# A change to a kernel

A Trainium2 kernel in raw Bass for eight cores. Each change is traced through the code before it is run; then its result is given, and at the end why.

## The inputs

From the reference program:

~~~python
kernel_name = 'mk_cond_resid_d2_seqx_r8_9a8d7d'
~~~

The reference program's inputs, by name, type and shape, before any split over the cores:

~~~text
x: float32 [128, 32, 256]
itok_Bx257_0_4111: int32 [128, 257]
itok_B_37_3939: int32 [128]
itok_B_0_7: int32 [128]
fside_8xS_0: float32 [8, 32]
L0_cond_Wq: float32 [256, 256]
L0_cond_Wk: float32 [128, 256]
L0_cond_Wv: float32 [128, 256]
L0_cond_Wo: float32 [256, 256]
L0_cond_q_norm_scale: float32 [32]
L0_cond_k_norm_scale: float32 [32]
L0_cond_k_blocks: float32 [4112, 4, 16, 32]
L0_cond_v_blocks: float32 [4112, 4, 16, 32]
L1_cond_weights: float32 [8, 32, 32]
~~~

## The kernel

This version passes the check below. Parts that the changes do not touch are left out, as marked.

~~~python
from contextlib import ExitStack
import concourse.bass as bass
from concourse import mybir
ALU = mybir.AluOpType
ACT = mybir.ActivationFunctionType
AX = mybir.AxisListType.X
F32 = mybir.dt.float32
BF16 = mybir.dt.bfloat16
I32 = mybir.dt.int32
P = 128
NCORES = 8
B, T, D = 128, 32, 256
OB = B // NCORES
G, M, HD = 4, 2, 32
HALF = HD // 2
GH = G * HD
ROW = 2 * GH
BLOCK, NBLK = 16, 257
CBLK = 16 * NBLK
CROWS = CBLK * BLOCK
WINDOW = 128
BT = P // T
QUADS = OB // BT
WIN = 160
REST = WIN - P
TILES = QUADS * (BT + 1)
# ... lines 27 to 30 left out
NROWS = NEW_FIRST + B * T // RUN * RUN_STEP
# ... lines 32 to 35 left out
NW = 3
JW = WINDOW // BLOCK + NW
NSUB = 8
EB = 8
NE = EB * JW
NH = OB // EB
SCALE = float(D) ** -0.5
EPS = 1e-6
BIG = 2.0 ** 100
SB = 32
CELLS = 64
BANK = 512
NTOK = B * T
# ... lines 49 to 55 left out
KV_USES = [("v", 0), ("v", 2), ("v", 4), ("v", 5), ("v", 6), ("v", 7), ("v", 8), ("v", 9), ("o", 0), ("o", 1), ("o", 2), ("o", 3)]
WEIGH_USES = [("v", 1), ("v", 3)]
def offsets(columns):
    at, n = {}, 0
    for name, width in columns:
# ... lines 61 to 70 stand in the diff
def attention_kernel(nc, ints, first, table, table_own, orders, aux, late, weights, xT, xown, rows, out):
    with ExitStack() as ctx:
        def sb(name, shape, dt=F32):
            return ctx.enter_context(nc.sbuf_tensor(name, shape, dt))
        def sem(name):
            return ctx.enter_context(nc.semaphore(name))
        def ps(name, cols):
            return ctx.enter_context(nc.psum_tensor(name, [P, cols], F32))
        xt_ps, pt_ps, o_ps, kv_ps = (ps(n, BANK) for n in ("xt_ps", "pt_ps", "o_ps", "kv_ps"))
# ... lines 80 to 86 stand in the diff
            return o_ps if ("v", p) in WEIGH_USES else kv_ps
        fst, lat = sb("fst", [P, NFIRST]), sb("lat", [P, NLATE])
        ints_sb = sb("ints_sb", [P, NINT], I32)
        tab = sb("tab", [P, NBLK], I32)
        tab_own = sb("tab_own", [P, NH, NBLK], I32)
        order_raw = sb("order_raw", [P, NORDER])
        wts, aux_sb = sb("wts", [P, NWEIGHT]), sb("aux_sb", [P, NAUX])
        scales = {w: sb(f"scale_{w}", [P, HD]) for w in "qk"}
        scales_s = {w: sb(f"scale_s_{w}", [P, HD]) for w in "qk"}
        xq = sb("xq", [P, QUADS, 2, P])
        x_res = sb("x_res", [P, QUADS, D])
        NSL = IO["subj"][0]
        slot_i, rest_i = sb("slot_i", [P, NSL], I32), sb("rest_i", [P, NSL], I32)
        slot, rest = sb("slot", [P, NSL]), sb("rest", [P, NSL])
        near = sb("near", [P, QUADS + OB])
# ... lines 102 to 108 stand in the diff
        mix = sb("mix", [P, OB, P])
        bias_own, bias = sb("bias_own", [P, QUADS, BT]), sb("bias", [P, QUADS])
        cover = sb("cover", [P, NW, BLOCK], BF16)
# ... lines 112 to 121 stand in the diff
        place = sb("place", [OB, BLOCK], I32)
        main_idx, main_slot = sb("main_idx", [P, SB], I32), sb("main_slot", [P, SB], I32)
        rest_cells = sb("rest_cells", [P, 2, SB], I32)
        rest_rows = sb("rest_rows", [P, 2, QUADS], I32)
        is_new, is_old, phase_new = sb("is_new", [P, TILES], I32), sb("is_old", [P, TILES], I32), sb("phase_new", [P, TILES])
        NT = TILES + QUADS
# ... lines 128 to 130 left out
        cc, ss = ({w: sb(f"{name}_{w}", [P, n, HD]) for w, n in (("k", TILES), ("q", QUADS))} for name in ("cc", "ss"))
        q_raw, q_sq, q_a, q_b, q_rot = (sb(n, [P, QUADS, M * GH]) for n in ("q_raw", "q_sq", "q_a", "q_b", "q_rot"))
        q_sum, q_rin = sb("q_sum", [P, QUADS * M * G]), sb("q_rin", [P, QUADS * M * G])
        qT = sb("qT", [P, QUADS, BT, M, T])
        xgT = [sb(f"xgT{i}", [P, 2, 2, P]) for i in range(2)]
        kv = sb("kv", [P, TILES, ROW])
        k_sq = sb("k_sq", [P, 2, GT, GH])
        k_a, k_b = sb("k_a", [P, GT, GH]), sb("k_b", [P, GT, GH])
        k_sum, k_rin = sb("k_sum", [P, 2, GT * G]), sb("k_rin", [P, 2, GT * G])
        kT = sb("kT", [P, QUADS, BT * WIN])
        start_a, low, last = sb("start_a", [P, QUADS]), sb("low", [P, QUADS]), sb("last", [P, QUADS])
        kept, upper = sb("kept", [P, QUADS, BLOCK]), sb("upper", [P, QUADS, REST])
        mask = sb("mask", [P, QUADS, WIN], BF16)
# ... lines 144 to 150 left out
        oT = [sb(f"oT{i}", [P, M, BT, T]) for i in range(2)]
        ob = sb("ob", [P, QUADS, D])
        def fc(name):
            return fst[:, FO[name][0]:FO[name][1]]
        def lc(name):
            return lat[:, LO[name][0]:LO[name][1]]
        wq = wts[:, WO["wq"][0]:WO["wq"][1]].rearrange("p (c n) -> p c n", c=2)
        wkv = wts[:, WO["wkv"][0]:WO["wkv"][1]].rearrange("p (c n) -> p c n", c=2)
# ... lines 159 to 165 stand in the diff
        rest_tok = rest[:, IO["tok"][0]:IO["tok"][1]]
        ints_in, fst_in, tab_in, own_in, order_in, aux_in, lat_in = (
            sem(n) for n in ("ints_in", "fst_in", "tab_in", "own_in", "order_in", "aux_in", "lat_in"))
        xq_in, wts_in, res_in = (sem(n) for n in ("xq_in", "wts_in", "res_in"))
        row_in = [sem(f"row_in{i}") for i in range(TILES)]
        out_done = sem("out_done")
# ... lines 172 to 180 stand in the diff
        sub_rdy, sub_done, mix_rdy, bias_rdy, mixed_done = (
            sem(n) for n in ("sub_rdy", "sub_done", "mix_rdy", "bias_rdy", "mixed_done"))
        q_proj, q_evac, q_sum_done, q_rin_done, q_halves, q_done, qt_ps_done, qt_done = (
            sem(n) for n in ("q_proj", "q_evac", "q_sum_done", "q_rin_done", "q_halves", "q_done", "qt_ps_done", "qt_done"))
        xt_done, kt_done, x_evac, k_evac, proj_done, sq_done, kv_evac, sum_done, halves_done, k_rin_done, rope_done = (
            sem(n) for n in ("xt_done", "kt_done", "x_evac", "k_evac", "proj_done", "sq_done", "kv_evac", "sum_done", "halves_done", "k_rin_done", "rope_done"))
        masked, half_done, s_done, min_done, exp_done, share_done, pt_done, pt_evac, pv_done = (
            sem(n) for n in ("masked", "half_done", "s_done", "min_done", "exp_done", "share_done", "pt_done", "pt_evac", "pv_done"))
        rest_turned, rest_evac, rest_done, o_evac, wo_done, ob_done = (
            sem(n) for n in ("rest_turned", "rest_evac", "rest_done", "o_evac", "wo_done", "ob_done"))
# ... lines 191 to 197 left out
        PARTS = [(k, slice(0, D), kv_ps) for k in range(QUADS - 1)]
        PARTS += [(QUADS - 1, slice(0, D // 2), kv_ps), (QUADS - 1, slice(D // 2, D), xt_ps)]
# ... lines 200 to 204 left out
            k, cols, _ = PARTS[n]
            engine.wait_ge(ob_done, n + 1)
            engine.dma_start(out[k * P:(k + 1) * P, cols], ob[:, k, cols]).then_inc(out_done, 16)
        @block.sync
# ... lines 209 to 217 stand in the diff
            for n in range(len(PARTS) - 1):
                store(sp, n)
            sp.wait_ge(out_done, 16 * len(PARTS))
        @block.gpsimd
        def _(pool):
            n_chain = [0]
            def link(ins):
# ... lines 225 to 244 stand in the diff
            pool.tensor_tensor(names[:, :, 2, :], wslot[:, :].rearrange("p (w o) -> p w o", o=1).broadcast_to([P, NW, BLOCK]),
                               cover[:, :, :], ALU.mult).then_inc(names_rdy, 1)
            def subject(c):
                pool.tensor_scalar(bias_of[:, c, :], chosen[:, c, :], ac("bias")[:, c:c + 1], None, ALU.mult)
                ins = pool.tensor_tensor(sub_of[:, c, :, :], sub_one[:, c, :].rearrange("p (b t) -> p b t", b=1).broadcast_to([P, OB, T]),
                                         chosen[:, c, :].rearrange("p (b o) -> p b o", o=1).broadcast_to([P, OB, T]), ALU.mult)
                ins.then_inc(sub_rdy, 1)
            pool.wait_ge(near_rdy, 1)
            for c in range(2):
                pool.tensor_scalar(chosen[:, c, :], subj_f, fc("scol")[:, c:c + 1], None, ALU.is_equal)
# ... lines 255 to 265 stand in the diff
                if i % 2 == 0 and i >= 8:
                    pool.wait_ge(x_evac, i // 2 - 3)
                pool.indirect_dma_start(kv[:, i, :], None, rows, bass.IndirectOffsetOnAxis(ap=idx, axis=0),
                                        bounds_check=NROWS - 1, oob_is_err=False).then_inc(row_in[i], 16)
# ... lines 270 to 273 left out
            for k in range(0, QUADS, 2):
                quarter_rows(k)
                pool.wait_ge(rest_rdy, BT)
                for n in (k, k + 1):
                    gather_rows(REST_TILE[n], rest_rows[:, 0, n:n + 1])
                quarter_rows(k + 1)
# ... lines 280 to 287 stand in the diff
                act.wait_ge(ang_rdy, 1)
                A(sin[:, :, :], red[:, :, :], ACT.Sin)
                A(cos[:, :, :], cosarg[:, :, :], ACT.Sin, bias=fc("halfpi")).then_inc(sin_done, 1)
            def queries(h):
                act.wait_ge(q_proj, h + 1)
                t = slice(2 * h, 2 * h + 2)
                A(q_raw[:, t, :].rearrange("p t n -> p (t n)"), q_ps[h], ACT.Copy)
                A(q_sq[:, t, :].rearrange("p t n -> p (t n)"), q_ps[h], ACT.Square, scale=HD ** -0.5).then_inc(q_evac, 1)
# ... lines 296 to 302 stand in the diff
                act.wait_ge(sub_done, 1)
                act.wait_ge(mix_zeroed, 1)
                for r in range(BT):
                    part = slice(r * T, (r + 1) * T)
                    ins = A(mix[part, :, r * T:(r + 1) * T], sub_ps[part, :].rearrange("p (b t) -> p b t", b=OB), ACT.Copy)
                ins.then_inc(mix_rdy, 1)
            def evac_x(p):
# ... lines 310 to 312 left out
                A(xgT[p % 2][:, :, :, :].rearrange("p t c q -> p (t c q)"), xt_ps[:, :], ACT.Copy).then_inc(x_evac, 1)
            def squares(p):
# ... lines 315 to 319 left out
                A(k_sq[:, g % 2, at:at + 2, :], kv_bank(p)[:, :].rearrange("p (t n) -> p t n", t=2)[:, :, 0:GH], ACT.Square,
                  scale=HD ** -0.5).then_inc(sq_done, 1)
            def inverse_roots(sums, roots, done):
                A(roots, sums, ACT.Ln, bias=fc("eps")).then_inc(act_chain, 1)
                n_act[0] += 1
                act.wait_ge(act_chain, n_act[0])
                A(roots, roots, ACT.Exp, scale=-0.5).then_inc(done, 1)
# ... lines 327 to 333 left out
            def evac_q():
                for k in range(QUADS):
                    act.wait_ge(qt_ps_done, k // 2 + 1)
                    A(qT[:, k, :, :, :].rearrange("p j m t -> p m j t"),
                      qT_ps[k // 2][:, k % 2 * M * P:(k % 2 + 1) * M * P].rearrange("p (m j t) -> p m j t", m=M, j=BT), ACT.Copy,
                      scale=-SCALE).then_inc(qt_done, 1)
            def evac_k(g):
                act.wait_ge(kt_done, g + 1)
                t0, t1 = GROUPS[g]
                if t1 - t0 == BT:
                    k = MAIN_TILE.index(t0)
                    ins = A(kT[:, k, :].rearrange("p (j n) -> p j n", n=WIN)[:, :, 0:P], xt_ps[:, :].rearrange("p (j n) -> p j n", n=P), ACT.Copy)
                else:
                    k = REST_TILE.index(t0)
                    ins = A(kT[:, k:k + 2, :].rearrange("p k (j n) -> p k j n", n=WIN)[:, :, :, P:WIN],
                            xt_ps[:, 0:2 * P].rearrange("p (k j n) -> p k j n", k=2, n=REST), ACT.Copy)
                ins.then_inc(k_evac, 1)
            def exps(b):
# ... lines 352 to 355 left out
                for m in range(M):
                    ins = A(prob[k % 2][:, m, j * WIN:(j + 1) * WIN], score_bank(b % 4)[:, m * WIN:(m + 1) * WIN], ACT.Exp,
                            bias=nmax[b // 2 % 2][:, b % 2, m:m + 1], scale=-1.0, accum_out=rsum[k % 2][:, j, m:m + 1])
                ins.then_inc(exp_done, 1)
            def evac_p(b):
# ... lines 361 to 363 left out
                A(pT[b % 2][:, :, :].rearrange("p m q -> p (m q)"), pt_ps[:, 0:M * P], ACT.Copy).then_inc(pt_evac, 1)
            def evac_rest(k):
# ... lines 366 to 370 left out
                for j in range(BT):
                    part = slice(j * REST, (j + 1) * REST)
                    ins = A(pT_rest[part, j, :, :].rearrange("p m q -> p (m q)"), pt_ps[part, M * P:2 * M * P], ACT.Copy)
                ins.then_inc(rest_evac, 1)
            def evac_o(k):
                act.wait_ge(rest_done, k + 1)
                if k >= 2:
                    act.wait_ge(wo_done, k - 1)
# ... lines 379 to 386 stand in the diff
            sines()
            masks()
            squares(0)
            evac_x(1)
# ... lines 391 to 463 left out
            store(act, QUADS)
        @block.vector
        def _(dve):
            n_chain = [0]
            def link(ins):
                n_chain[0] += 1
# ... lines 470 to 476 stand in the diff
                link(V.tensor_tensor(a, pos[:, :].rearrange("p (t o) -> p t o", o=1).broadcast_to(shape),
                                     fc("inv").rearrange("p (o d) -> p o d", o=1).broadcast_to(shape), ALU.mult))
                link(V.tensor_scalar(n_turns, a, INV2PI, MAGIC, ALU.mult, ALU.add))
                link(V.tensor_scalar(n_turns, n_turns, MAGIC, None, ALU.subtract))
                for c in TWO_PI:
                    link(V.scalar_tensor_tensor(r, n_turns, -c, a if c == TWO_PI[0] else r, ALU.mult, ALU.add))
# ... lines 483 to 488 stand in the diff
            V.tensor_copy(slot[:, :], slot_i[:, :])
# ... lines 490 to 521 stand in the diff
                ins = V.scalar_tensor_tensor(
# ... lines 523 to 533 stand in the diff
                ins = V.scalar_tensor_tensor(
                    value[:, w, :, :], lost_ps[:, w * BLOCK:(w + 1) * BLOCK].rearrange("p (a o) -> p a o", a=1).broadcast_to([P, 3, BLOCK]),
                    0.0, names[:, w, :, :], ALU.is_equal, ALU.mult)
            ins.then_inc(value_rdy, 1)
# ... lines 538 to 544 stand in the diff
            dve.wait_ge(pool_zeroed, 2)
            def plane(a):
                return found_ps[:, a * CELLS:(a + 1) * CELLS]
            V.tensor_copy(new_row[:, :], plane(0))
            link(V.tensor_copy(cells[:, 1, :], plane(2)))
            link(V.tensor_tensor(new_row[:, :], new_row[:, :], plane(1), ALU.add))
            link(V.tensor_tensor(cells[:, 0, :], new_row[:, :], old_row[:, :], ALU.max))
            link(V.copy_predicated(cells[0:OB, :, 0:BLOCK], place[:, :].rearrange("p (a o) -> p a o", a=1).broadcast_to([OB, 2, BLOCK]),
                                   cells[0:OB, :, 2 * BLOCK:3 * BLOCK]))
# ... lines 554 to 556 left out
            link(ins)
# ... lines 558 to 560 left out
            link(V.transpose(main_slot[:, :], cells[:, 1, 0:SB]))
# ... lines 562 to 573 left out
            V.tensor_scalar(new_0, idx_0, float(NEW_FIRST), None, ALU.is_ge)
            V.tensor_scalar(new_1, idx_1, float(NEW_FIRST), None, ALU.is_ge)
            link(V.tensor_scalar(new_r, of_rest(rest_rows[:, 0, :]), float(NEW_FIRST), None, ALU.is_ge))
            V.tensor_scalar(pos[:, TILES:NT], tok_p, fc("tcol"), None, ALU.add)
            link(V.tensor_scalar(phase_new[:, :], is_new[:, :], fc("phase"), None, ALU.mult))
            V.tensor_scalar(is_old[:, :], is_new[:, :], 0, None, ALU.is_equal)
# ... lines 580 to 582 left out
            V.scalar_tensor_tensor(pos_0, slot_0, float(BLOCK), ph_0, ALU.mult, ALU.add)
            V.scalar_tensor_tensor(pos_1, slot_1, float(BLOCK), ph_1, ALU.mult, ALU.add)
            link(V.scalar_tensor_tensor(pos_r, of_rest(rest_rows[:, 1, :]), float(BLOCK), ph_r, ALU.mult, ALU.add))
            angles()
            def query_sums():
                dve.wait_ge(q_evac, 2)
                V.tensor_reduce(q_sum[:, :], q_sq[:, :, :].rearrange("p t (h d) -> p (t h) d", d=HD), AX, ALU.add).then_inc(q_sum_done, 1)
            def bounds():
                V.tensor_scalar(start_a[:, :], rest_tok, fc("tcol"), float(T - 1), ALU.add, ALU.subtract)
                link(V.tensor_scalar(low[:, :], tok_p, -1.0, float(WINDOW - 1), ALU.mult, ALU.add))
                link(V.scalar_tensor_tensor(low[:, :], low[:, :], fc("tcol"), rest_tok, ALU.max, ALU.add))
                V.tensor_scalar(low[:, :], low[:, :], 1.0, BIG, ALU.add, ALU.mult).then_inc(low_rdy, 1)
# ... lines 595 to 601 stand in the diff
            def kept_mask():
                dve.wait_ge(mask_rdy, QUADS + 1)
                V.tensor_tensor(mask[:, :, 0:BLOCK], mask[:, :, 0:BLOCK], kept[:, :, :], ALU.mult).then_inc(mask_kept, 1)
            def own_bias():
                dve.wait_ge(sub_done, 1)
                link(V.tensor_tensor(bias_own[:, :, :], bias_ps[:, 0:OB].rearrange("p (k j) -> p k j", j=BT),
                                     fc("own").rearrange("p (k j) -> p k j", k=1).broadcast_to([P, QUADS, BT]), ALU.mult))
                V.tensor_reduce(bias[:, :], bias_own[:, :, :], AX, ALU.add).then_inc(bias_rdy, 1)
            def scale_tables():
                dve.wait_ge(lat_in, 16)
                for w in "qk":
                    ins = V.tensor_scalar(scales[w][:, :], lc("scale_" + w), 1.0, None, ALU.add)
                link(ins)
                for w in "qk":
                    V.tensor_scalar(scales_s[w][:, 0:HALF], scales[w][:, HALF:HD], -1.0, None, ALU.mult)
                    ins = V.tensor_copy(scales_s[w][:, HALF:HD], scales[w][:, 0:HALF])
                link(ins)
            def tables(w, first, n):
                for dest, src, sc in ((cc[w], cos, scales[w]), (ss[w], sin, scales_s[w])):
                    ins = V.tensor_tensor(dest[:, :, :].rearrange("p t (h d) -> p t h d", h=2),
                                          src[:, first:first + n, :].rearrange("p t (h d) -> p t h d", h=1).broadcast_to([P, n, 2, HALF]),
                                          sc[:, :].rearrange("p (t h d) -> p t h d", t=1, h=2).broadcast_to([P, n, 2, HALF]), ALU.mult)
                return ins
            def rope_tables():
                dve.wait_ge(sin_done, 1)
                tables("q", TILES, QUADS)
                link(tables("k", 0, TILES))
                link(V.copy_predicated(cc["k"][:, :, :], is_old[:, :].rearrange("p (t o) -> p t o", o=1).broadcast_to([P, TILES, HD]),
                                       ones[:, 0:HD].rearrange("p (t d) -> p t d", t=1).broadcast_to([P, TILES, HD])))
# ... lines 631 to 638 left out
            def query_halves():
                halves(q_b[:, :, :], q_raw[:, :, :], ss["q"], M * G, QUADS)
                V.tensor_tensor(
                    q_a[:, :, :].rearrange("p t (h d) -> p t h d", d=HD), q_raw[:, :, :].rearrange("p t (h d) -> p t h d", d=HD),
                    cc["q"][:, :, :].rearrange("p t (o d) -> p t o d", o=1).broadcast_to([P, QUADS, M * G, HD]), ALU.mult).then_inc(q_halves, 1)
# ... lines 644 to 655 left out
            def group_halves(g):
# ... lines 657 to 659 left out
                V.tensor_reduce(k_sum[:, k, 0:n * G], k_sq[:, k, 0:n, :].rearrange("p t (h d) -> p (t h) d", d=HD), AX, ALU.add).then_inc(sum_done, 1)
# ... lines 661 to 695 left out
            def result(n):
# ... lines 697 to 699 left out
                V.tensor_scalar(ob[:, k, cols], projected(n), bias[:, k:k + 1], None, ALU.add).then_inc(ob_done, 1)
# ... lines 701 to 760 left out
        def _(pe):
            mm, tr = nc.tensor.matmul, nc.tensor.transpose
            def queries(h):
                for t in (2 * h, 2 * h + 1):
                    for ch in range(2):
                        ins = mm(q_ps[h][:, (t % 2) * 256:(t % 2 + 1) * 256], xq[:, t, ch, :], wq[:, ch, :], start=(ch == 0), stop=(ch == 1))
# ... lines 767 to 775 left out
                    what, n = uses[at - 1]
                    pe.wait_ge(kv_evac if what == "v" else ob_done, n + 1)
            def turn_x(p):
                free_turn(("x", p))
# ... lines 780 to 786 stand in the diff
                free_bank(WEIGH_USES if ("v", p) in WEIGH_USES else KV_USES, ("v", p))
                for t in range(2):
                    for ch in range(2):
                        ins = mm(kv_bank(p)[:, t * ROW:(t + 1) * ROW], xgT[p % 2][:, t, ch, :], wkv[:, ch, :], start=(ch == 0), stop=(ch == 1))
                ins.then_inc(proj_done, 1)
            def turn_k(g):
# ... lines 793 to 806 stand in the diff
                pe.wait_ge(old_rdy, 1)
                for c in range(2):
                    mm(sub_ps, ac("same"), sub_of[:, c, :, :].rearrange("p b t -> p (b t)"), start=(c == 0), stop=(c == 1))
                for c in range(2):
                    ins = mm(bias_ps[:, 0:OB], ac("same"), bias_of[:, c, :], start=(c == 0), stop=(c == 1))
                ins.then_inc(sub_done, 1)
            def mix_x(n):
                k, cols, bank = PARTS[n]
# ... lines 815 to 817 left out
                if bank is xt_ps:
# ... lines 819 to 821 left out
                for j in range(BT):
                    part = slice(j * T, (j + 1) * T)
                    ins = mm(projected(n)[part, :], mix[part, BT * k + j, part], x_res[part, k, cols], start=True, stop=False)
                ins.then_inc(mixed_done, 1)
            def masks(u):
# ... lines 827 to 831 left out
                elif u == 1:
                    pe.wait_ge(q_evac, 2)
                    pe.wait_ge(qt_done, QUADS)
                else:
                    pe.wait_ge(exp_done, 2 * u - 2)
                for b in (2 * u, 2 * u + 1):
                    k, j = batch_of(b)
                    mm(score_bank(b % 4)[:, 0:M * WIN], one_hot[:, j, :], mask[:, k, :].rearrange("p (m s) -> p m s", m=1).broadcast_to([P, M, WIN]),
# ... lines 840 to 848 left out
            def first_scores(u):
                pe.wait_ge(k_evac, keys_of(u // 2))
                if u == 0:
                    pe.wait_ge(qt_done, QUADS)
# ... lines 853 to 858 left out
            def turn_p(b):
# ... lines 860 to 867 left out
                for m in range(M):
                    ins = mm(pt_ps[:, m * P:(m + 1) * P], prob[k % 2][:, m, j * WIN:j * WIN + P], share[:, b % (2 * BT), m, :], start=True, stop=True)
                ins.then_inc(pt_done, 1)
            def turn_rest(k):
                pe.wait_ge(pt_evac, BT * (k + 1))
                for m in range(M):
                    for j in range(BT):
                        ins = mm(pt_ps[j * REST:(j + 1) * REST, (M + m) * P:(M + m + 1) * P], prob[k % 2][:, m, j * WIN + P:(j + 1) * WIN],
                                 share[:, (BT * k + j) % (2 * BT), m, :], start=True, stop=True)
                ins.then_inc(rest_turned, 1)
            def weigh(b):
# ... lines 879 to 884 left out
                for g in range(G):
                    ins = mm(o_ps[g * HD:(g + 1) * HD, j * M * T:(j + 1) * M * T], kv[:, MAIN_TILE[k] + j, GH + g * HD:GH + (g + 1) * HD],
                             pT[b % 2][:, g // 2, g % 2 * M * T:(g % 2 + 1) * M * T], start=(j == 0), stop=False)
                ins.then_inc(pv_done, 1)
            def weigh_rest(k):
                pe.wait_ge(rest_evac, k + 1)
                for g in range(G):
                    ins = mm(o_ps[g * HD:(g + 1) * HD, 0:BT * M * T], kv[:, REST_TILE[k], GH + g * HD:GH + (g + 1) * HD],
                             pT_rest[:, :, g // 2, g % 2 * M * T:(g % 2 + 1) * M * T], start=False, stop=True)
                ins.then_inc(rest_done, 1)
            def out_proj(n):
                k, cols, _ = PARTS[n]
                pe.wait_ge(o_evac, k + 1)
                pe.wait_ge(mixed_done, MIXED.index(n) + 1)
                for m in range(M):
                    ins = mm(projected(n), oT[k % 2][:, m, :, :].rearrange("p b t -> p (b t)"), wo[:, m, cols], start=False, stop=(m == M - 1))
# ... lines 901 to 921 stand in the diff
            at_block = {j: divmod(j, 2) for j in range(JW - NW)} | {JW - 3: (1, 2), JW - 2: (1, 3), JW - 1: (0, 2)}
            for j, (c, q) in at_block.items():
                for w in range(NW):
                    ins = mm(planes[c * SB:c * SB + OB, :, q * BLOCK:(q + 1) * BLOCK], match[:, w, j, :],
                             value[:, w, :, :].rearrange("p a o -> p (a o)"), start=(w == 0), stop=(w == NW - 1))
# ... lines 927 to 932 stand in the diff
            pe.wait_ge(match_rdy, 1)
            subjects()
            turn_x(0)
            project(0)
# ... lines 937 to 1035 left out
def host_constants(q_scale, k_scale, wo, wsub, fside):
    import numpy as np
    p = np.arange(P)
    e = np.arange(P)
    j_of = e // EB
    group_c = np.where(j_of < 8, j_of // 2, np.where(j_of < 10, 1, 0))
    group_q = np.where(j_of < 8, j_of % 2, np.where(j_of == 9, 3, 2))
    def bits(a):
# ... lines 1044 to 1051 stand in the diff
        "target": np.stack([SB * group_c + EB * h + e % EB for h in range(NH)], axis=1),
        "group": group_q[:, None],
        "run_at": (RUN_STEP * (RUN_FIRST + p * T // RUN))[:, None],
        "run_in": (p * T % RUN)[:, None],
        "inv": np.tile(np.float32(1) / np.power(np.float32(10000), np.arange(HALF, dtype=np.float32) / np.float32(HALF)), (P, 1)),
        "halfpi": np.full((P, 1), HALF_PI),
        "eps": np.full((P, 1), EPS),
        "scol": p[:, None] // T + BT * np.arange(2)[None, :],
        "own": (p // T)[:, None] == np.arange(BT)[None, :],
    }
    x = {
# ... lines 1063 to 1069 stand in the diff
        "scale_k": np.tile(k_scale, (P, 1)),
        "one_hot": bits(p[:, None, None] == (T * np.arange(BT)[:, None] + np.arange(P)[None, :] % T)[None, :, :]).reshape(P, BT * P // 2),
        "wo": wo,
    }
    d = np.arange(2 * NW - 1)[:, None]
    order = np.where(d < NW - 1, np.arange(P)[None, :] <= p[:, None, None], np.arange(P)[None, :] < p[:, None, None])
    def joined(d, at):
        return np.ascontiguousarray(np.concatenate([np.asarray(d[n], np.float32) for n in at], axis=1))
    return joined(f, FO), joined(x, AO), joined(u, LO), np.ascontiguousarray(bits(order).reshape(P, NORDER))
def build(nc, arrays):
    args = [nc.dram_tensor(f"in_{name}", shape, dt, kind="ExternalInput").ap() for name, shape, dt in arrays]
    out = nc.dram_tensor("out", (OB * T, D), F32, kind="ExternalOutput").ap()
    attention_kernel(nc, *args, out)
def kernel(x, itok_Bx257_0_4111, itok_B_37_3939, itok_B_0_7, fside_8xS_0, L0_cond_Wq, L0_cond_Wk, L0_cond_Wv,
           L0_cond_Wo, L0_cond_q_norm_scale, L0_cond_k_norm_scale, L0_cond_k_blocks, L0_cond_v_blocks,
           L1_cond_weights):
    import numpy as np
    import concourse.bacc as bacc
    from concourse.bass_utils import run_bass_kernel_spmd as run
    a = np.asarray
    xf = a(x).reshape(B * T, D)
    rows = np.zeros((NROWS, ROW), np.float32)
    rows[:CROWS, :GH] = a(L0_cond_k_blocks).transpose(0, 2, 1, 3).reshape(CROWS, GH)
    rows[:CROWS, GH:] = a(L0_cond_v_blocks).transpose(0, 2, 1, 3).reshape(CROWS, GH)
    for r in range(NTOK // RUN):
        rows[NEW_FIRST + r * RUN_STEP:NEW_FIRST + r * RUN_STEP + RUN] = xf[r * RUN:(r + 1) * RUN]
    wq = a(L0_cond_Wq).reshape(G, M, HD, D).transpose(1, 0, 2, 3).reshape(M * GH, D).T
    wo = a(L0_cond_Wo).reshape(D, G, M, HD).transpose(2, 1, 3, 0).reshape(M * GH, D)
    first, aux, late, orders = host_constants(a(L0_cond_q_norm_scale), a(L0_cond_k_norm_scale),
                                              wo.reshape(M, P, D).transpose(1, 0, 2).reshape(P, M * D), a(L1_cond_weights), a(fside_8xS_0))
    wkv = np.concatenate([a(L0_cond_Wk), a(L0_cond_Wv)], axis=0).T
    shared = {
        "table": a(itok_Bx257_0_4111), "first": first, "orders": orders, "aux": aux, "late": late,
        "weights": np.concatenate([w.reshape(2, P, ROW).transpose(1, 0, 2).reshape(P, 2 * ROW) for w in (wq, wkv)], axis=1),
# ... lines 1104 to 1109 left out
    for core in range(NCORES):
# ... lines 1111 to 1114 left out
        ints[:NE, IO["entry"][0]:IO["entry"][1]] = np.tile(po.reshape(NH, EB).T, (JW, 1))
# ... lines 1116 to 1118 left out
        mine = dict(shared, ints=ints, xown=xo.reshape(QUADS, P, D).transpose(1, 0, 2), xT=xo.reshape(QUADS, P, 2, P).transpose(3, 0, 2, 1),
                    table_own=np.tile(shared["table"][own].reshape(NH, EB, NBLK).transpose(1, 0, 2), (JW, 1, 1)))
# ... lines 1121 to 1125 left out
~~~

## The check

Each version is built for the chip and then run in the instruction-level simulator with its race detector on. The run must end, and the outputs must be finite and agree with the reference within bounds. A version can fail by a data race, a semaphore race, a deadlock, NaN or inf, wrong values, a read of memory that it has not written, or a refusal by the build. The simulator fills memory that was never written with NaN and refuses most reads of bytes that still belong to an earlier tile. The race detector takes semaphore waits and drains, with what follows from them, as order. Queue order serves between TensorE's matmuls and transposes, except in the row-tile case below; on another engine it does not order a compute instruction's write after an earlier compute instruction's read, whatever the distance. It also counts as data races, when nothing orders them, two engines on one PSUM bank and 32-partition quadrant, reads included; two matmuls from different row tiles of one tiling mode into one bank and quadrant; and two Pool instructions in which different Q7 cores both read or both write the same 16 partitions, the cores being counted from each operand's start partition. A wait on an engine's compute instruction covers its earlier compute instructions. Most reads of SBUF or PSUM bytes last written under another tensor's name are refused, padding included.

## Change 1, to the kernel above

~~~diff
--- before.py
+++ after.py
@@ -61,10 +61,10 @@
         at[name] = (n, n + width)
         n += width
     return at, n
-FO, NFIRST = offsets([("iota", NBLK), ("pcol", 1), ("jcol", 1), ("tcol", 1), ("phase", 1), ("target", NH), ("group", 1), ("run_at", 1),
+FO, NFIRST = offsets([("jcol", 1), ("tcol", 1), ("phase", 1), ("target", NH), ("group", 1), ("run_at", 1),
                       ("run_in", 1), ("inv", HALF), ("halfpi", 1), ("eps", 1), ("scol", 2), ("own", BT)])
 LO, NLATE = offsets([("scale_q", HD), ("scale_k", HD), ("one_hot", BT * P // 2), ("wo", M * D)])
-AO, NAUX = offsets([("wsub", 2 * T), ("bias", 2), ("same", P), ("ident", P)])
+AO, NAUX = offsets([("wsub", 2 * T), ("bias", 2), ("same", P)])
 WO, NWEIGHT = offsets([("wq", 2 * M * GH), ("wkv", 2 * ROW)])
 NORDER = (2 * NW - 1) * P // 2
 IO, NINT = offsets([("all", 1), ("entry", NH), ("own", 1), ("tok", QUADS), ("subj", OB)])
@@ -80,7 +80,7 @@
         s_ps = ps("s_ps", 4 * BANK)
         def score_bank(i):
             return s_ps[:, i * BANK:(i + 1) * BANK]
-        ids_ps, eid_ps, lost_ps, found_ps = score_bank(0), score_bank(1), o_ps, pt_ps
+        ids_ps, eid_ps, far_ps, own_ps, lost_ps, found_ps = (*(score_bank(i) for i in range(4)), o_ps, pt_ps)
         q_ps, qT_ps = (score_bank(2), score_bank(3)), (pt_ps, score_bank(2))
         sub_ps, bias_ps = score_bank(0), score_bank(1)
         def kv_bank(p):
@@ -102,7 +102,6 @@
         wslot, eslot = sb("wslot", [P, NW]), sb("eslot", [NE, NH])
         wid, eid = sb("wid", [P, NW]), sb("eid", [NE, NH])
         junk = sb("junk", [P, NW + NH, NBLK])
-        diag_w, diag_e = sb("diag_w", [P, NW, P]), sb("diag_e", [NE, NH, NE])
         target, diag_g = sb("target", [NE, NH, P]), sb("diag_g", [NE, NH, CELLS // BLOCK])
         chosen, sub_one = sb("chosen", [P, 2, OB]), sb("sub_one", [P, 2, T])
         sub_of, bias_of = sb("sub_of", [P, 2, OB, T]), sb("bias_of", [P, 2, OB])
@@ -112,10 +111,11 @@
         in_run = sb("in_run", [P, NW * BLOCK])
         names = sb("names", [P, NW, 3, BLOCK])
         ones = sb("ones", [P, P])
-        nothing = sb("nothing", [P, BANK], BF16)
+        nothing = sb("nothing", [P, 3 * CELLS], BF16)
+        iota, apart, ident = sb("iota", [P, NBLK]), sb("apart", [P, P]), sb("ident", [P, P])
         later = sb("later", [P, NW, NW, P], BF16)
         match = sb("match", [P, NW, JW, OB], BF16)
-        near_ids = sb("near_ids", [P, NH * NE])
+        near_far = sb("near_far", [P, NH * NE])
         value = sb("value", [P, NW, 3, BLOCK], BF16)
         old_row, new_row = sb("old_row", [P, CELLS]), sb("new_row", [P, CELLS])
         cells = sb("cells", [P, 2, CELLS], I32)
@@ -159,7 +159,6 @@
         wo = lc("wo").rearrange("p (m d) -> p m d", m=M)
         def ac(name):
             return aux_sb[:, AO[name][0]:AO[name][1]]
-        ident = ac("ident")
         one_hot = lc("one_hot").bitcast(BF16).rearrange("p (j q) -> p j q", j=BT)
         order = order_raw[:, :].bitcast(BF16).rearrange("p (w b) -> p w b", b=P)
         tok_p, subj_f = near[:, 0:QUADS], near[:, QUADS:QUADS + OB]
@@ -172,9 +171,9 @@
         chain, act_chain, pool_chain, pool_zeroed, mix_zeroed, rest_zeroed = (
             sem(n) for n in ("chain", "act_chain", "pool_chain", "pool_zeroed", "mix_zeroed", "rest_zeroed"))
         near_rdy, target_rdy, wslot_rdy, cover_rdy, names_rdy = (sem(n) for n in ("near_rdy", "target_rdy", "wslot_rdy", "cover_rdy", "names_rdy"))
-        diag_rdy, ids_done, later_rdy, lost_done = (sem(n) for n in ("diag_rdy", "ids_done", "later_rdy", "lost_done"))
-        near_ids_rdy, match_rdy, value_rdy, old_rdy, found_done = (
-            sem(n) for n in ("near_ids_rdy", "match_rdy", "value_rdy", "old_rdy", "found_done"))
+        iota_rdy, ident_rdy, wid_rdy, eid_rdy, group_rdy = (sem(n) for n in ("iota_rdy", "ident_rdy", "wid_rdy", "eid_rdy", "group_rdy"))
+        ids_done, near_done, own_done, later_rdy, lost_done = (sem(n) for n in ("ids_done", "near_done", "own_done", "later_rdy", "lost_done"))
+        match_rdy, value_rdy, old_rdy, found_done = (sem(n) for n in ("match_rdy", "value_rdy", "old_rdy", "found_done"))
         idx_rdy, rest_rdy = sem("idx_rdy"), sem("rest_rdy")
         low_rdy, upper_rdy, mask_rdy, mask_kept, ang_rdy, sin_done = (
             sem(n) for n in ("low_rdy", "upper_rdy", "mask_rdy", "mask_kept", "ang_rdy", "sin_done"))
@@ -209,9 +208,8 @@
         def _(sp):
             sp.dma_start(ints_sb[:, :], ints).then_inc(ints_in, 16)
             sp.dma_start(tab[:, :], table).then_inc(tab_in, 16)
-            sp.dma_start(tab_own[0:NE, :, :], table_own).then_inc(own_in, 16)
-            sp.dma_start(order_raw[:, :], orders).then_inc(order_in, 16)
             sp.dma_start(aux_sb[:, :], aux).then_inc(aux_in, 16)
+            sp.dma_start(xq[:, :, :, :], xT).then_inc(xq_in, 16)
             sp.dma_start(wts[:, :], weights).then_inc(wts_in, 16)
             sp.dma_start(lat[:, :], late).then_inc(lat_in, 16)
             sp.dma_start(x_res[:, :, :], xown).then_inc(res_in, 16)
@@ -225,20 +223,23 @@
                 n_chain[0] += 1
                 ins.then_inc(pool_chain, 1)
                 pool.wait_ge(pool_chain, n_chain[0])
+            pool.iota(apart[:, :], [[1, P]], base=0, channel_multiplier=-1, allow_small_or_imprecise_dtypes=True).then_inc(iota_rdy, 1)
+            pool.iota(iota[:, :], [[1, NBLK]], base=0, channel_multiplier=0, allow_small_or_imprecise_dtypes=True).then_inc(iota_rdy, 1)
             pool.memset(nothing[:, :], 0.0).then_inc(pool_zeroed, 1)
             pool.memset(ones[:, :], 1.0)
             pool.memset(cover[:, 1, :], 1.0)
             pool.memset(cells[:, :, :], 0).then_inc(pool_zeroed, 1)
             pool.memset(pT_rest[:, :, :, :], 0.0).then_inc(rest_zeroed, 1)
             pool.wait_ge(fst_in, 16)
+            pool.wait_ge(iota_rdy, 2)
             pool.wait_ge(wslot_rdy, 1)
-            pool.tensor_scalar(cover[:, 0, :], fc("iota")[:, 0:BLOCK], rest[:, 0:1], None, ALU.is_ge)
-            ins = pool.tensor_scalar(cover[:, 2, :], fc("iota")[:, 0:BLOCK], rest[:, 0:1], None, ALU.is_lt)
+            pool.tensor_scalar(cover[:, 0, :], iota[:, 0:BLOCK], rest[:, 0:1], None, ALU.is_ge)
+            ins = pool.tensor_scalar(cover[:, 2, :], iota[:, 0:BLOCK], rest[:, 0:1], None, ALU.is_lt)
             ins.then_inc(cover_rdy, 1)
             for h in range(NH):
-                ins = pool.tensor_scalar(target[:, h, :], fc("iota")[0:NE, 0:P], fc("target")[0:NE, h:h + 1], None, ALU.is_equal)
+                ins = pool.tensor_scalar(target[:, h, :], iota[0:NE, 0:P], fc("target")[0:NE, h:h + 1], None, ALU.is_equal)
             ins.then_inc(target_rdy, 1)
-            link(pool.tensor_scalar(in_run[:, :], fc("iota")[:, 0:NW * BLOCK], rest[:, 0:1], fc("run_in"), ALU.subtract, ALU.add))
+            link(pool.tensor_scalar(in_run[:, :], iota[:, 0:NW * BLOCK], rest[:, 0:1], fc("run_in"), ALU.subtract, ALU.add))
             pool.wait_ge(cover_rdy, 1)
             pool.tensor_scalar(names[:, :, 0, :], cover[:, :, :], fc("run_at"), None, ALU.mult)
             pool.tensor_tensor(names[:, :, 1, :], in_run[:, :].rearrange("p (w o) -> p w o", w=NW), cover[:, :, :], ALU.mult)
@@ -255,11 +256,6 @@
             pool.wait_ge(aux_in, 16)
             link(pool.tensor_tensor(sub_one[:, :, :], ac("wsub").rearrange("p (c t) -> p c t", c=2),
                                     ac("same")[:, 0:T].rearrange("p (c t) -> p c t", c=1).broadcast_to([P, 2, T]), ALU.add))
-            w = NW - 1
-            pool.wait_ge(near_ids_rdy, 1)
-            pool.tensor_scalar(match[:, w, :, :].rearrange("p j (h b) -> p h j b", h=NH),
-                               near_ids[:, :].rearrange("p (h j b) -> p h j b", h=NH, j=JW),
-                               wid[:, w:w + 1], None, ALU.is_equal).then_inc(match_rdy, 1)
             for c in range(2):
                 subject(c)
             def gather_rows(i, idx):
@@ -280,8 +276,9 @@
         @block.scalar
         def _(act):
             act.dma_start(fst[:, :], first).then_inc(fst_in, 16)
+            act.dma_start(tab_own[0:NE, :, :], table_own).then_inc(own_in, 16)
+            act.dma_start(order_raw[:, :], orders).then_inc(order_in, 16)
             nc.scalar.preload_act_table(ACT.Sin)
-            act.dma_start(xq[:, :, :, :], xT).then_inc(xq_in, 16)
             A = nc.scalar.activation
             n_act = [0]
             def sines():
@@ -296,7 +293,7 @@
             def masks():
                 act.wait_ge(low_rdy, 1)
                 for k in range(QUADS):
-                    A(mask[:, k, 0:WINDOW], fc("iota")[:, 0:WINDOW], ACT.Relu, bias=low[:, k:k + 1], scale=-BIG).then_inc(mask_rdy, 1)
+                    A(mask[:, k, 0:WINDOW], iota[:, 0:WINDOW], ACT.Relu, bias=low[:, k:k + 1], scale=-BIG).then_inc(mask_rdy, 1)
                 act.wait_ge(upper_rdy, 1)
                 A(mask[:, :, WINDOW:WIN], upper[:, :, :], ACT.Copy, scale=BIG).then_inc(mask_rdy, 1)
             def evac_mix():
@@ -379,8 +376,15 @@
                 A(oT[k % 2][:, :, :, :].rearrange("p m b t -> p b m t"), o_ps[:, 0:BT * M * T].rearrange("p (b m t) -> p b m t", b=BT, m=M), ACT.Copy)\
                     .then_inc(o_evac, 1)
             act.wait_ge(fst_in, 16)
-            act.wait_ge(ids_done, 2)
-            A(near_ids[:, :], eid_ps[:, 0:NH * NE], ACT.Copy).then_inc(near_ids_rdy, 1)
+            w = NW - 1
+            act.wait_ge(iota_rdy, 2)
+            act.wait_ge(wid_rdy, NW)
+            act.wait_ge(near_done, 1)
+            A(near_far[:, :], far_ps[:, 0:NH * NE], ACT.Square, bias=wid[:, w:w + 1], scale=-1.0).then_inc(act_chain, 1)
+            n_act[0] += 1
+            act.wait_ge(act_chain, n_act[0])
+            A(match[:, w, :, :].rearrange("p j (h b) -> p h j b", h=NH), near_far[:, :].rearrange("p (h j b) -> p h j b", h=NH, j=JW),
+              ACT.Relu, bias=1.0, scale=-1.0).then_inc(match_rdy, 1)
             queries(0)
             queries(1)
             evac_x(0)
@@ -470,7 +474,7 @@
                 ins.then_inc(chain, 1)
                 dve.wait_ge(chain, n_chain[0])
             V = nc.vector
-            iota16 = fc("iota")[:, 0:BLOCK]
+            iota16 = iota[:, 0:BLOCK]
             def angles():
                 shape = [P, NT, HALF]
                 a, n_turns, r = ang[:, :, :], turns_of[:, :, :], red[:, :, :]
@@ -483,6 +487,8 @@
                 link(V.tensor_scalar(r, r, PI_IN, -PI_IN, ALU.min, ALU.max))
                 V.scalar_tensor_tensor(cosarg[:, :, :], r, -1.0, r, ALU.mult, ALU.min).then_inc(ang_rdy, 1)
             V.memset(mix[:, :, :], 0.0).then_inc(mix_zeroed, 1)
+            dve.wait_ge(iota_rdy, 2)
+            V.tensor_scalar(ident[:, :], apart[:, :], 0.0, None, ALU.is_equal).then_inc(ident_rdy, 1)
             dve.wait_ge(ints_in, 16)
             V.tensor_scalar(slot_i[:, :], ints_sb[:, 0:NSL], 4, None, ALU.arith_shift_right)
             link(V.tensor_scalar(rest_i[:, :], ints_sb[:, 0:NSL], BLOCK - 1, None, ALU.bitwise_and))
@@ -490,32 +496,20 @@
             V.tensor_copy(near[:, :], ints_sb[:, IO["tok"][0]:NINT]).then_inc(near_rdy, 1)
             link(V.tensor_copy(rest[:, :], rest_i[:, :]))
             dve.wait_ge(fst_in, 16)
-            V.tensor_scalar(wslot[:, :], fc("iota")[:, 0:NW], slot[:, 0:1], float(NBLK - 1), ALU.add, ALU.min).then_inc(wslot_rdy, 1)
+            V.tensor_scalar(wslot[:, :], iota[:, 0:NW], slot[:, 0:1], float(NBLK - 1), ALU.add, ALU.min).then_inc(wslot_rdy, 1)
             link(V.tensor_scalar(eslot[:, :], slot[0:NE, 1:1 + NH], fc("jcol")[0:NE, :], 0.0, ALU.add, ALU.max))
             V.tensor_scalar(eslot[:, :], eslot[:, :], float(NBLK - 1), None, ALU.min)
             own = IO["own"][0]
             link(V.tensor_scalar(place[:, :], iota16[0:OB, :], rest[0:OB, own:own + 1], None, ALU.is_le))
             dve.wait_ge(tab_in, 16)
             for w in range(NW):
-                ins = V.scalar_tensor_tensor(junk[:, w, :], fc("iota"), wslot[:, w:w + 1], tab[:, :], ALU.is_equal, ALU.mult,
-                                             accum_out=wid[:, w:w + 1])
-            link(ins)
-            for w in range(NW):
-                ins = V.scalar_tensor_tensor(diag_w[:, w, :], fc("iota")[:, 0:P], fc("pcol"), wid[:, w:w + 1].broadcast_to([P, P]),
-                                             ALU.is_equal, ALU.mult)
-            ins.then_inc(diag_rdy, 1)
+                V.scalar_tensor_tensor(junk[:, w, :], iota[:, :], wslot[:, w:w + 1], tab[:, :], ALU.is_equal, ALU.mult,
+                                       accum_out=wid[:, w:w + 1]).then_inc(wid_rdy, 1)
             dve.wait_ge(own_in, 16)
             for h in range(NH):
-                ins = V.scalar_tensor_tensor(junk[0:NE, NW + h, :], fc("iota")[0:NE, :], eslot[:, h:h + 1], tab_own[0:NE, h, :],
-                                             ALU.is_equal, ALU.mult, accum_out=eid[:, h:h + 1])
-            link(ins)
-            for h in range(NH):
-                V.scalar_tensor_tensor(diag_e[:, h, :], fc("iota")[0:NE, 0:NE], fc("pcol")[0:NE, :], eid[:, h:h + 1].broadcast_to([NE, NE]),
-                                       ALU.is_equal, ALU.mult)
-            for h in range(NH):
-                ins = V.scalar_tensor_tensor(diag_g[:, h, :], fc("iota")[0:NE, 0:CELLS // BLOCK], fc("group")[0:NE, :],
-                                             eid[:, h:h + 1].broadcast_to([NE, CELLS // BLOCK]), ALU.is_equal, ALU.mult)
-            ins.then_inc(diag_rdy, 1)
+                V.scalar_tensor_tensor(junk[0:NE, NW + h, :], iota[0:NE, :], eslot[:, h:h + 1], tab_own[0:NE, h, :],
+                                       ALU.is_equal, ALU.mult, accum_out=eid[:, h:h + 1]).then_inc(eid_rdy, 1)
+            dve.wait_ge(wid_rdy, NW)
             dve.wait_ge(ids_done, 1)
             dve.wait_ge(order_in, 16)
             for w in range(NW):
@@ -523,11 +517,16 @@
                     later[:, w, :, :].rearrange("p w b -> p (w b)"), ids_ps[:, 0:NW * P], wid[:, w:w + 1],
                     order[:, NW - 1 - w:2 * NW - 1 - w, :].rearrange("p w b -> p (w b)"), ALU.is_equal, ALU.mult)
             ins.then_inc(later_rdy, 1)
-            dve.wait_ge(near_ids_rdy, 1)
+            dve.wait_ge(near_done, 1)
             for w in range(NW - 1):
                 V.tensor_scalar(match[:, w, :, :].rearrange("p j (h b) -> p h j b", h=NH),
                                 eid_ps[:, 0:NH * NE].rearrange("p (h j b) -> p h j b", h=NH, j=JW),
                                 wid[:, w:w + 1], None, ALU.is_equal)
+            dve.wait_ge(eid_rdy, NH)
+            for h in range(NH):
+                ins = V.scalar_tensor_tensor(diag_g[:, h, :], iota[0:NE, 0:CELLS // BLOCK], fc("group")[0:NE, :],
+                                             eid[:, h:h + 1].broadcast_to([NE, CELLS // BLOCK]), ALU.is_equal, ALU.mult)
+            ins.then_inc(group_rdy, 1)
             dve.wait_ge(lost_done, 1)
             dve.wait_ge(names_rdy, 1)
             for w in range(NW):
@@ -538,7 +537,8 @@
             def f4(a):
                 return a.rearrange("p (q o) -> p q o", o=BLOCK)
             NQ = CELLS // BLOCK
-            V.scalar_tensor_tensor(f4(old_row[:, :]), eid_ps[:, 256:256 + NQ].rearrange("p (q o) -> p q o", o=1).broadcast_to([P, NQ, BLOCK]),
+            dve.wait_ge(own_done, 1)
+            V.scalar_tensor_tensor(f4(old_row[:, :]), own_ps[:, 0:NQ].rearrange("p (q o) -> p q o", o=1).broadcast_to([P, NQ, BLOCK]),
                                    float(BLOCK), iota16.rearrange("p (q o) -> p q o", q=1).broadcast_to([P, NQ, BLOCK]), ALU.mult, ALU.add)\
                 .then_inc(old_rdy, 1)
             dve.wait_ge(found_done, 1)
@@ -595,7 +595,7 @@
                 def bc(a, n):
                     return a.rearrange("p (k o) -> p k o", o=1).broadcast_to([P, QUADS, n])
                 def io(n):
-                    return fc("iota")[:, 0:n].rearrange("p (k o) -> p k o", k=1).broadcast_to([P, QUADS, n])
+                    return iota[:, 0:n].rearrange("p (k o) -> p k o", k=1).broadcast_to([P, QUADS, n])
                 V.tensor_tensor(kept[:, :, :], io(BLOCK), bc(start_a[:, :], BLOCK), ALU.is_ge)
                 link(V.tensor_scalar(last[:, :], start_a[:, :], float(T), None, ALU.add))
                 V.tensor_tensor(upper[:, :, :], io(REST), bc(last[:, :], REST), ALU.is_ge).then_inc(upper_rdy, 1)
@@ -780,7 +780,7 @@
                 for t in range(2):
                     pe.wait_ge(row_in[2 * p + t], 16)
                     for ch in range(2):
-                        ins = tr(xt_ps[:, (t * 2 + ch) * P:(t * 2 + ch + 1) * P], kv[:, 2 * p + t, ch * P:(ch + 1) * P], ident)
+                        ins = tr(xt_ps[:, (t * 2 + ch) * P:(t * 2 + ch + 1) * P], kv[:, 2 * p + t, ch * P:(ch + 1) * P], ident[:, :])
                 ins.then_inc(xt_done, 1)
             def project(p):
                 pe.wait_ge(x_evac, p + 1)
@@ -793,14 +793,14 @@
                 pe.wait_ge(rope_done, g + 1)
                 free_turn(("k", g))
                 for n, i in enumerate(range(*GROUPS[g])):
-                    ins = tr(xt_ps[:, n * P:(n + 1) * P], kv[:, i, 0:GH], ident)
+                    ins = tr(xt_ps[:, n * P:(n + 1) * P], kv[:, i, 0:GH], ident[:, :])
                 ins.then_inc(kt_done, 1)
             def turn_q():
                 pe.wait_ge(q_done, 1)
                 for h in range(2):
                     for t in (2 * h, 2 * h + 1):
                         for m in range(M):
-                            ins = tr(qT_ps[h][:, ((t % 2) * M + m) * P:((t % 2) * M + m + 1) * P], q_rot[:, t, m * GH:(m + 1) * GH], ident)
+                            ins = tr(qT_ps[h][:, ((t % 2) * M + m) * P:((t % 2) * M + m + 1) * P], q_rot[:, t, m * GH:(m + 1) * GH], ident[:, :])
                     ins.then_inc(qt_ps_done, 1)
             def subjects():
                 pe.wait_ge(sub_rdy, 2)
@@ -901,21 +901,28 @@
                 ins.then_inc(wo_done, 1)
             pe.wait_ge(pool_zeroed, 1)
             mm(found_ps[:, 0:3 * CELLS], nothing[:, 0:P], nothing[:, 0:3 * CELLS], start=True, stop=True)
-            pe.wait_ge(diag_rdy, 1)
-            pe.wait_ge(pool_zeroed, 2)
-            mm(ids_ps[:, 0:NW * P], ones[:, :], diag_w[:, :, :].rearrange("p w b -> p (w b)"), start=True, stop=True).then_inc(ids_done, 1)
-            pe.wait_ge(diag_rdy, 2)
-            mm(eid_ps[:, 0:NH * NE], ones[0:NE, :], diag_e[:, :, :].rearrange("p h e -> p (h e)"), start=True, stop=True)
-            pe.wait_ge(target_rdy, 1)
+            pe.wait_ge(ident_rdy, 1)
+            for w in range(NW):
+                pe.wait_ge(wid_rdy, w + 1)
+                ins = mm(ids_ps[:, w * P:(w + 1) * P], wid[:, w:w + 1].broadcast_to([P, P]), ident[:, :], start=True, stop=True)
+            ins.then_inc(ids_done, 1)
             for h in range(NH):
-                ins = mm(eid_ps[:, 256:256 + CELLS // BLOCK], target[:, h, :], diag_g[:, h, :], start=(h == 0), stop=(h == NH - 1))
-            ins.then_inc(ids_done, 1)
+                pe.wait_ge(eid_rdy, h + 1)
+                for bank in (far_ps, eid_ps):
+                    ins = mm(bank[:, h * NE:(h + 1) * NE], eid[:, h:h + 1].broadcast_to([NE, P]), ident[0:NE, 0:NE], start=True, stop=True)
+            ins.then_inc(near_done, 1)
             pe.wait_ge(later_rdy, 1)
             pe.wait_ge(cover_rdy, 1)
             for w in range(NW):
                 for w2 in range(NW):
                     ins = mm(lost_ps[:, w * BLOCK:(w + 1) * BLOCK], later[:, w2, w, :], cover[:, w2, :], start=(w2 == 0), stop=(w2 == NW - 1))
             ins.then_inc(lost_done, 1)
+            pe.wait_ge(group_rdy, 1)
+            pe.wait_ge(target_rdy, 1)
+            for h in range(NH):
+                ins = mm(own_ps[:, 0:CELLS // BLOCK], target[:, h, :], diag_g[:, h, :], start=(h == 0), stop=(h == NH - 1))
+            ins.then_inc(own_done, 1)
+            pe.wait_ge(pool_zeroed, 2)
             pe.wait_ge(value_rdy, 1)
             pe.wait_ge(match_rdy, 1)
             planes = found_ps[:, 0:3 * CELLS].rearrange("p (a n) -> p a n", a=3)
@@ -927,6 +934,7 @@
             ins.then_inc(found_done, 1)
             pe.wait_ge(xq_in, 16)
             pe.wait_ge(wts_in, 16)
+            pe.wait_ge(old_rdy, 1)
             for h in range(2):
                 queries(h)
             pe.wait_ge(aux_in, 16)
@@ -1044,8 +1052,6 @@
         f = np.ascontiguousarray(a, np.float32)
         return (f.view(np.uint32) >> 16).astype(np.uint16).view(np.float32)
     f = {
-        "iota": np.tile(np.arange(NBLK), (P, 1)),
-        "pcol": p[:, None],
         "jcol": (p // EB - WINDOW // BLOCK)[:, None],
         "tcol": (p % T)[:, None],
         "phase": (p % BLOCK)[:, None],
@@ -1063,7 +1069,6 @@
         "wsub": wsub.reshape(2, P, T).transpose(1, 0, 2).reshape(P, 2 * T),
         "bias": fside.reshape(2, P).T,
         "same": (p % T)[:, None] == (p % T)[None, :],
-        "ident": np.eye(P),
     }
     u = {
         "scale_q": np.tile(q_scale, (P, 1)),
~~~

### Trace

**1. Hunks in order.**
- Offsets: `iota` and `pcol` leave `first`; `ident` leaves `aux`.
- PSUM names: `far_ps` is score bank 2 and `own_ps` is score bank 3. `ids_ps` and `eid_ps` stay in banks 0 and 1, `lost_ps` is `o_ps`, `found_ps` is `pt_ps`.
- SBUF: `diag_w`, `diag_e` and `near_ids` go. `iota`, `apart`, `ident` and `near_far` come. `nothing` shrinks from 512 to 192 columns.
- Semaphores: `diag_rdy` and `near_ids_rdy` go. `iota_rdy`, `ident_rdy`, `wid_rdy`, `eid_rdy`, `group_rdy`, `near_done` and `own_done` come.
- SP and ACT: the loads `tab_own` and `order_raw` move to ACT, `xq` to SP.
- Pool: two `iota` instructions are added, the comparisons read the `iota` tensor, and the match for w=2 is removed.
- ACT: Square and Relu compute the match for w=2; `masks` reads `iota`.
- DVE: makes `ident`, signals each `wid` and `eid` column, makes `diag_g` later, reads `own_ps`.
- PE: broadcast columns times `ident` replace ones times diagonals; `own_ps` is written after `lost_ps`; waits move.
- Host: the dict entries go.

**2. Offsets and host.** `joined(f, FO)` and `joined(x, AO)` walk the names of the dictionaries FO and AO. The names removed from FO (`iota`, `pcol`) and AO (`ident`) are the entries removed from `f` and `x`. The printed readers of `fc("iota")` and `fc("pcol")` are all rewritten or deleted, and `ident` is now `ident[:, :]` at three transposes. SBUF per partition: added 257·4 + 512 + 512 = 2052 bytes; removed 1536 for `diag_w`, 704 for `diag_e`, 640 for `nothing`, 258·4 from `fst` and 512 from `aux_sb`. The total falls.

**3. `nothing`.** The printed reads are `nothing[:, 0:P]` and `nothing[:, 0:3 * CELLS]`, with 3·64 = 192 columns, and P = 128 fits. PE waits `pool_zeroed` 1, which the memset of `nothing` raises. Any use in left-out PE lines cannot be judged from here.

**4. Who writes `iota`, `apart` and `ident`?** Pool writes both tensors, each with an increment, and every first reader waits for 2: Pool itself before `cover`, DVE before `ident`, ACT before its Square and therefore before `masks`. The Pool reader of `iota[0:NE, 0:P]` starts at partition 0 like the writer, and the wait stands between them anyway, which the Trainium skill's GPSIMD reference demands where cores differ. Values: `apart` is column minus partition, so equality with 0 gives the identity. `ident_rdy` is raised once and PE waits for 1 before its first read. Row 0 of `iota` runs 0 to 256 on each partition, as the host table did. Later transposes come after that same PE wait.

**5. `wid` and `eid` publication.** The DVE loop raises `wid_rdy` to 1, 2, 3. PE waits `w + 1`: 1 for column 0, 2 for column 1, 3 for column 2. Only DVE raises it, in order, so no other increment can meet a wait. Could the accumulator output land after the increment? The old code also took its wait for the `accum_out` from that instruction's semaphore, through `link(ins)`, so the instruction's completion includes it. `wslot` was ordered by the `link` on `eslot`, and the second `eslot` write by the `link` on `place`. DVE's own later reads follow `wait_ge(wid_rdy, NW)` and `wait_ge(eid_rdy, NH)`. With NH = 2, `eid_rdy` reaches 2.

**6. The new matmuls.** For ids, lhsT is `wid[:, w:w+1]` broadcast to [128, 128] and rhs is `ident`: out[p, b] = sum over k of wid[k]·(k==b) = wid[b]. The old form gave the same. For ids of entries, JW = 8 + 3 = 11 and NE = 88: lhsT [88, 128], rhs [88, 88], output columns h·88 to (h+1)·88, ending at 176. Both operands are fp32 in SBUF and start at partition 0. A step of 0 along the free dimension is an ordinary element step, and nothing in the skill's matmul rules forbids it on the stationary side. Each group has one matmul with start, so clearing the bits of a bank never hurts an open sum: the other columns keep their data. K = 88 starts at row 0 like the rest, so no second row tile is involved.

**7. Bank conflicts.**
- Bank 0: PE writes, `ids_done`, DVE reads for `later`. PE's next printed write there is `sub_ps`, after `old_rdy`, which is later on DVE.
- Bank 1: PE writes up to `near_done`, DVE reads for w = 0, 1. The next write, `bias_ps`, is also behind `old_rdy`.
- Bank 2: ACT's Square reads after `near_done`. `queries(0)` writes here. PE has waited `match_rdy` 1, raised by the later Relu, so the Square is finished.
- Bank 3: `own_ps` is accumulated for h = 0, 1, then `own_done`, then DVE reads. `queries(1)` would collide with that read; the added `pe.wait_ge(old_rdy, 1)` stands before it and `old_rdy` is raised by the very instruction that reads.
- While ACT reads bank 2, PE writes `o_ps` and bank 3, and DVE reads banks 0 and 1. All are different banks.

**8. The ACT match.** far − wid is formed as wid − far, exact for ids to 4111. The square is 0 on a hit and at least 1 otherwise. Relu(1 − d²) gives 1 on a hit, 0 for |d| = 1 and for greater d. Even 4111² passing 2^24 only rounds a large number. Is `near_far` safe? `act_chain` is raised and waited with `n_act` counted to 1, and `inverse_roots` continues that count. The output view is [P, 2, 11, 8], three free dimensions, into bf16 SBUF. `bias=1.0` is a float immediate; the skill's activation page allows immediates for bias, and how the builder carries that value is not printed. ACT writes w = 2, DVE writes w = 0, 1: disjoint bytes.

**9. PE's inputs to the found sum.** `match` planes 0 and 1 precede `value_rdy` on DVE; plane 2 is `match_rdy`. `cover[:, 1, :]` comes from a Pool memset before the instruction that raises `cover_rdy`, so that wait covers it although `pool_zeroed` 2 is now waited later. `ones` is no longer read by the printed PE code. `target` and `diag_g` have `target_rdy` and `group_rdy`; `diag_g` rereads the finished `eid`.

**10. Deadlock?** DVE: wid, eid, wait `ids_done`, later, wait `near_done`, match, group, wait `lost_done`, value, wait `own_done`, old, wait `found_done`. PE: ids, near, wait `later_rdy`, lost, wait `group_rdy`, own, wait `value_rdy` and `match_rdy`, found, wait `old_rdy`. Group is issued before DVE's wait for `lost_done`, and own before PE's wait for value. Old needs only own. ACT needs `near_done` and `wid_rdy`. Pool no longer waits on ACT at all, and its `names_rdy` needs only `fst_in`, `wslot_rdy`, `iota_rdy` and Pool's own `pool_chain` and `cover_rdy`. No cycle closes.

**11. Moved loads.** `own_in`, `order_in` and `xq_in` keep one increment of 16 each, and the readers keep their waits. Nothing depended on queue order.

**12. Weighing.** No fault was found. The riskiest new access is the DVE read of `own_ps` in bank 3, which `queries(1)` overwrites; it is closed by `pe.wait_ge(old_rdy, 1)` before the queries. Remaining doubt lies in the builder's taking of the float bias and the zero-step stationary operand, and in left-out uses of `nothing`. The forecast is a pass.

Verdict before the run: it passes the check (chance of passing: 86 in 100).

### Result

The version passed the check. It also gave the right result on a Trainium2 chip.

## Why change 1 passed

A near version failed with a data race:

~~~text
PsumBankConflict: PSUM bank conflict (core 0): Activation READ(s_ps) and the earlier DVE READ(s_ps) both use PSUM bank 5, partitions 0-31, and nothing orders them: the earlier instruction is DVE instruction #21 and engine Activation is only synchronized with DVE instructions through #16.
[cut]
~~~

From that version to this one:

~~~diff
--- before.py
+++ after.py
@@ -81,5 +81,5 @@
         def score_bank(i):
             return s_ps[:, i * BANK:(i + 1) * BANK]
-        ids_ps, eid_ps, lost_ps, found_ps = score_bank(0), score_bank(1), o_ps, pt_ps
+        ids_ps, eid_ps, far_ps, own_ps, lost_ps, found_ps = (*(score_bank(i) for i in range(4)), o_ps, pt_ps)
         q_ps, qT_ps = (score_bank(2), score_bank(3)), (pt_ps, score_bank(2))
         sub_ps, bias_ps = score_bank(0), score_bank(1)
@@ -381,5 +381,5 @@
             act.wait_ge(wid_rdy, NW)
             act.wait_ge(near_done, 1)
-            A(near_far[:, :], eid_ps[:, 0:NH * NE], ACT.Square, bias=wid[:, w:w + 1], scale=-1.0).then_inc(act_chain, 1)
+            A(near_far[:, :], far_ps[:, 0:NH * NE], ACT.Square, bias=wid[:, w:w + 1], scale=-1.0).then_inc(act_chain, 1)
             n_act[0] += 1
             act.wait_ge(act_chain, n_act[0])
@@ -539,5 +539,5 @@
             NQ = CELLS // BLOCK
             dve.wait_ge(own_done, 1)
-            V.scalar_tensor_tensor(f4(old_row[:, :]), eid_ps[:, 256:256 + NQ].rearrange("p (q o) -> p q o", o=1).broadcast_to([P, NQ, BLOCK]),
+            V.scalar_tensor_tensor(f4(old_row[:, :]), own_ps[:, 0:NQ].rearrange("p (q o) -> p q o", o=1).broadcast_to([P, NQ, BLOCK]),
                                    float(BLOCK), iota16.rearrange("p (q o) -> p q o", q=1).broadcast_to([P, NQ, BLOCK]), ALU.mult, ALU.add)\
                 .then_inc(old_rdy, 1)
@@ -909,5 +909,6 @@
             for h in range(NH):
                 pe.wait_ge(eid_rdy, h + 1)
-                ins = mm(eid_ps[:, h * NE:(h + 1) * NE], eid[:, h:h + 1].broadcast_to([NE, P]), ident[0:NE, 0:NE], start=True, stop=True)
+                for bank in (far_ps, eid_ps):
+                    ins = mm(bank[:, h * NE:(h + 1) * NE], eid[:, h:h + 1].broadcast_to([NE, P]), ident[0:NE, 0:NE], start=True, stop=True)
             ins.then_inc(near_done, 1)
             pe.wait_ge(later_rdy, 1)
@@ -920,5 +921,5 @@
             pe.wait_ge(target_rdy, 1)
             for h in range(NH):
-                ins = mm(eid_ps[:, 256:256 + CELLS // BLOCK], target[:, h, :], diag_g[:, h, :], start=(h == 0), stop=(h == NH - 1))
+                ins = mm(own_ps[:, 0:CELLS // BLOCK], target[:, h, :], diag_g[:, h, :], start=(h == 0), stop=(h == NH - 1))
             ins.then_inc(own_done, 1)
             pe.wait_ge(pool_zeroed, 2)
@@ -934,4 +935,5 @@
             pe.wait_ge(xq_in, 16)
             pe.wait_ge(wts_in, 16)
+            pe.wait_ge(old_rdy, 1)
             for h in range(2):
                 queries(h)
~~~

The delicate place is the match for w = 2, which ACT computes while DVE computes w = 0 and 1 from the same entry ids. Both engines are released by `near_done`, and nothing orders one's reads against the other's. The check's rule counts two engines on one PSUM bank and quadrant as a race, reads included. The PSUM page measures the same for a ScalarE read with a VectorE read.

Here PE writes the ids twice, `for bank in (far_ps, eid_ps)`. ACT squares `far_ps` (score bank 2) and DVE compares `eid_ps` (score bank 1).

The near version let ACT read `eid_ps` as well, and its message names Activation and DVE reads of `s_ps` in bank 5. Four one-bank tensors precede `s_ps`, so bank 5 is likely score bank 1. Counting the printed DVE instructions from 1, #16 is the second `eid` reduction, which `eid_rdy` publishes to PE and `near_done` passes on. #21 is likely the w = 1 match, beyond that order.

The own-slot sum also left `eid_ps`. There the waits in front of it, `group_rdy` and `target_rdy` the nearest, would have put it after DVE's reads of that bank but not after ACT's. It is now in `own_ps`, score bank 3, and `pe.wait_ge(old_rdy, 1)` holds `queries(1)` until DVE has read it.

The trace in hindsight. The forecast was right. Step 7 decided it: ACT reads bank 2 while DVE reads banks 0 and 1, and `old_rdy` guards the reuse of bank 3. Step 12 called the bank 3 reuse riskiest; the near run failed at the ACT and DVE pair, which step 7 had closed.

Step 10 is false in "Pool no longer waits on ACT at all": `pool.wait_ge(x_evac, i // 2 - 3)` waits for ACT's `x_evac`. Only the match's wait on `near_ids_rdy` was removed.

Step 5 let the old code's behaviour vouch for `accum_out`. The pass settles that for the simulator, along with the float bias, the zero-step stationary operand and the left-out uses of `nothing`; the chip run gave right results too.

To carry over. When work on one PSUM result is split between ACT and DVE and one semaphore releases both, check that each reads its own bank or 32-partition quadrant, or that a wait orders the two reads, and that every bank taken for a copy is guarded before its next PE write.
